# Peeling in the software-pipeline step driver `run_steps`, and the chunk handshake of the sync engine on the general path

A Trainium2 kernel in raw Bass, reviewed for correctness before it was run.

## The reference

~~~python
import numpy as np
import jax
import jax.numpy as jnp
def _softmax(x, axis=-1):
    return jax.nn.softmax(x, axis=axis)
def _gelu(x):
    return jax.nn.gelu(x, approximate=True)
def _silu(x):
    return jax.nn.silu(x)
def _sigmoid(x):
    return jax.nn.sigmoid(x)
def _layernorm(x, axis=-1, eps=1e-05):
    m = jnp.mean(x, axis=axis, keepdims=True)
    v = jnp.var(x, axis=axis, keepdims=True)
    return (x - m) / jnp.sqrt(v + eps)
def _scatter_add(tgt, idx, src, axis=0):
    return tgt.at[idx].add(src)
def _segment_sum(src, seg, n):
    return jax.ops.segment_sum(src, seg, n)
kernel_name = 'mk_gnn_resnorm_d1_gnn_r64_036fb8'
def setup_inputs(seed: int=0):
    np.random.seed(seed)
    _w = jnp.asarray
    def _rec_inputs():
        import jax
        import jax.numpy as jnp
        _gk = jax.random.key(seed)
        x = -0.0002117 + 1 * jax.random.normal(jax.random.fold_in(_gk, 1), (50000, 512), jnp.float32)
        _s = jax.random.randint(jax.random.fold_in(_gk, 2), (6250,), 0, 50000, jnp.int32)
        _d = jax.random.randint(jax.random.fold_in(_gk, 3), (6250,), 0, 50000, jnp.int32)
        _loop = jnp.arange(50000, dtype=jnp.int32)
        src = jnp.concatenate([_s, _d, _loop])
        dst = jnp.concatenate([_d, _s, _loop])
        _o = jnp.argsort(dst, stable=True)
        src = src[_o]
        dst = dst[_o]
        return (x, src, dst)
    x, src, dst = _rec_inputs()
    def _L0_gnn_setup():
        import jax, jax.numpy as jnp
        import numpy as np
        N_NODES = 50000
        N_EDGES = 1500000
        D = 512
        LN_EPS = 1e-05
        def _layer_norm(x, gamma, beta):
            mu = jnp.mean(x, axis=-1, keepdims=True)
            var = jnp.mean(jnp.square(x - mu), axis=-1, keepdims=True)
            return (x - mu) * jax.lax.rsqrt(var + LN_EPS) * gamma + beta
        key = jax.random.key(seed)
        ks = jax.random.split(key, 8)
        scale = 1.0 / np.sqrt(D)
        return {'node_feature': jax.random.normal(ks[0], (N_NODES, D), dtype=jnp.float32), 'edge_index': jax.random.randint(ks[1], (2, N_EDGES), 0, N_NODES, dtype=jnp.int32), 'W_l': jax.random.uniform(ks[2], (D, D), jnp.float32, -scale, scale), 'b_l': jnp.zeros((D,), jnp.float32), 'W_r': jax.random.uniform(ks[3], (D, D), jnp.float32, -scale, scale), 'gamma': jnp.ones((D,), jnp.float32), 'beta': jnp.zeros((D,), jnp.float32)}
    _L0_gnn_all = _L0_gnn_setup()
    _L0_gnn_in = {k: v for k, v in _L0_gnn_all.items() if k in ('W_l', 'b_l', 'W_r', 'gamma', 'beta')}
    del _L0_gnn_all
    return {'x': x, 'src': src, 'dst': dst, 'L0_gnn_W_l': _L0_gnn_in['W_l'], 'L0_gnn_b_l': _L0_gnn_in['b_l'], 'L0_gnn_W_r': _L0_gnn_in['W_r'], 'L0_gnn_gamma': _L0_gnn_in['gamma'], 'L0_gnn_beta': _L0_gnn_in['beta']}
def reference(x, src, dst, L0_gnn_W_l, L0_gnn_b_l, L0_gnn_W_r, L0_gnn_gamma, L0_gnn_beta):
    import jax
    import jax.numpy as jnp
    def _L0_gnn_ref(node_feature, edge_index, W_l, b_l, W_r, gamma, beta):
        import jax, jax.numpy as jnp
        import numpy as np
        N_NODES = 50000
        N_EDGES = 1500000
        D = 512
        LN_EPS = 1e-05
        def _layer_norm(x, gamma, beta):
            mu = jnp.mean(x, axis=-1, keepdims=True)
            var = jnp.mean(jnp.square(x - mu), axis=-1, keepdims=True)
            return (x - mu) * jax.lax.rsqrt(var + LN_EPS) * gamma + beta
        n = node_feature.shape[0]
        residual = node_feature
        h = _layer_norm(node_feature, gamma, beta)
        src, dst = (edge_index[0], edge_index[1])
        summed = jax.ops.segment_sum(h[src], dst, num_segments=n)
        cnt = jax.ops.segment_sum(jnp.ones((src.shape[0],), h.dtype), dst, num_segments=n)
        mean = summed / jnp.maximum(cnt, 1.0)[:, None]
        out = mean @ W_l.T + b_l + h @ W_r.T
        out = jax.nn.relu(out)
        return out + residual
    edge_index = jnp.stack([src, dst])
    x = _layernorm(x + _L0_gnn_ref(x, edge_index, L0_gnn_W_l, L0_gnn_b_l, L0_gnn_W_r, L0_gnn_gamma, L0_gnn_beta), axis=-1)
    return x
_drawn_inputs = setup_inputs
def setup_inputs(seed=0):
    import zlib
    import numpy as np
    out = dict(_drawn_inputs(seed))
    spreads = {'L0_gnn_b_l': (0.0, 0.1), 'L0_gnn_gamma': (1.0, 0.2), 'L0_gnn_beta': (0.0, 0.28)}
    factors = {}
    for name, (base, spread) in spreads.items():
        noise = np.random.default_rng([zlib.crc32(name.encode()), seed]).standard_normal(out[name].shape)
        drawn = base * np.exp(spread * noise) if base else spread * noise
        out[name] = jnp.asarray(drawn.astype(out[name].dtype))
    for name, factor in factors.items():
        out[name] = (out[name] * factor).astype(out[name].dtype)
    return out
~~~

## The kernel before

This version passed the check below.

Parts that the change does not touch are left out, as marked.

~~~python
import concourse.bass as bass
from concourse import mybir
from contextlib import ExitStack
LANES = 128
PAIR = 2
UNROLL = 6
FIRST = 4
WINDOW = 128
STRIDE = 120
RUN = WINDOW - STRIDE + 1
FAR = 1 << 20
class Step:
    def __init__(self, at, total, reg=None):
        self.at, self.total, self.reg = at, total, reg
    def plus(self, k):
        return Step(self.at + k, self.total, self.reg)
    def exists(self):
        return self.reg is not None or 0 <= self.at < self.total
    def times(self, m, k):
        if self.reg is None:
            return m * self.at + k
        return self.reg * (m * UNROLL) + (m * self.at + k)
    def slot(self, n):
        return self.at % n
    def turn(self, n, m=1, k=0):
        if self.reg is None:
            return m * (self.at // n) + k
        return self.reg * (m * (UNROLL // n)) + (m * (self.at // n) + k)
def run_steps(eng, total, ahead, behind, body):
    loops = max(total - 1 - ahead - FIRST, 0) // UNROLL
    for at in range(-ahead, FIRST):
        body(Step(at, total))
    if loops:
        with eng.Fori(0, loops) as reg:
            for u in range(UNROLL):
                body(Step(FIRST + u, total, reg))
    for at in range(FIRST + UNROLL * loops, total + behind):
        body(Step(at, total))
def gnn_kernel(nc, x, src, dst, w_l, b_l, w_r, gamma, beta, out):
    f32, f32r, i32 = mybir.dt.float32, mybir.dt.float32r, mybir.dt.int32
    ALU, ACT, AX = mybir.AluOpType, mybir.ActivationFunctionType, mybir.AxisListType
    N, D = x.shape
    E = src.shape[0]
    KC = D // LANES
    EPS = 1e-5
    GROUP = PAIR * LANES
    NG = -(-N // GROUP)
    P = max(p for p in range(1, LANES + 1) if E % p == 0)
    C = E // P
    MORE = max(E - N, 0)
    NA = max(-(-MORE // (PAIR * STRIDE)), 1)
    ROWS = NA * PAIR * STRIDE + WINDOW
    BODIES = NG // UNROLL
    PER_BODY = -(-C // BODIES)
    QUOTA = [PER_BODY * (u + 1) // UNROLL - PER_BODY * u // UNROLL for u in range(UNROLL)]
    CPAD = PER_BODY * -(-NG // UNROLL)
    SUMW = D + 4
    NT = -(-N // LANES)
    SROWS = LANES * -(-(N + LANES) // LANES)
    dense = nc.dram_tensor("dense_edges", (ROWS, 3), i32, kind="Internal").ap()
    sums = nc.dram_tensor("pass_b_sums", (N, D), f32, kind="Internal").ap()
    table = nc.dram_tensor("sum_table", (SROWS, SUMW), f32, kind="Internal").ap()
    ctx = ExitStack()
    with ctx:
        def sb(name, shape, dt=f32):
            return ctx.enter_context(nc.sbuf_tensor(name, shape, dt))
        def sem(name):
            return ctx.enter_context(nc.semaphore(name))
        wl_hi, wl_lo = sb("wl_hi", [LANES, KC, D], f32r), sb("wl_lo", [LANES, KC, D], f32r)
        wr_hi, wr_lo = sb("wr_hi", [LANES, KC, D], f32r), sb("wr_lo", [LANES, KC, D], f32r)
        ws_hi, ws_lo = sb("ws_hi", [LANES, KC, D], f32r), sb("ws_lo", [LANES, KC, D], f32r)
        bias_l, bias_r, bias_s = sb("bias_l", [LANES, D]), sb("bias_r", [LANES, D]), sb("bias_s", [LANES, D])
        ident, ones = sb("ident", [LANES, LANES]), sb("ones", [LANES, LANES])
        eps1, eps4 = sb("eps1", [LANES, 1]), sb("eps4", [LANES, 1])
        X = sb("x_rows", [LANES, UNROLL, PAIR, D])
        G = sb("src_rows", [LANES, 2, PAIR, D])
        ZX = sb("z_rows", [LANES, 2, PAIR, D])
        ZG = sb("z_src", [LANES, 2, PAIR, D])
        XT = sb("z_T", [LANES, 2, PAIR, D])
        T = sb("sums", [LANES, 2, PAIR, D])
        XH, XL = sb("z_T_hi", [LANES, 2, PAIR, D], f32r), sb("z_T_lo", [LANES, 2, PAIR, D], f32r)
        SH, SL = sb("mean_T_hi", [LANES, D], f32r), sb("mean_T_lo", [LANES, D], f32r)
        Y = sb("y_rows", [LANES, 2, PAIR, D])
        O = sb("out_rows", [LANES, 2, PAIR, D])
        SEL = sb("same_dst", [LANES, 2, PAIR, LANES])
        DB = sb("dst_wide", [LANES, 2, PAIR, LANES])
        def stats(name):
            return (sb(name + "_bn", [LANES, 2, PAIR, 6]), sb(name + "_mv", [LANES, 2, PAIR, 2]),
                    sb(name + "_sd", [LANES, 2, PAIR]), sb(name + "_rs", [LANES, 2, PAIR]),
                    sb(name + "_nm", [LANES, 2, PAIR]))
        xs, gs, ys = stats("xst"), stats("gst"), stats("yst")
        IDX = sb("edge_idx", [LANES, UNROLL, PAIR, 3], i32)
        NID = sb("node_idx", [LANES, UNROLL, PAIR], i32)
        DCF = sb("dst_f", [LANES, UNROLL, PAIR])
        CNT, RC = sb("count", [LANES, UNROLL, PAIR]), sb("rcount", [LANES, UNROLL, PAIR])
        slot_far = sb("slot_far", [LANES, PAIR])
        lane_no = sb("lane_no", [LANES, 1])
        earlier = sb("earlier", [LANES, LANES])
        e_d, e_s = sb("e_dst", [P, C], i32), sb("e_src", [P, C], i32)
        e_next, e_prev = sb("e_next", [P, C], i32), sb("e_prev", [P, C], i32)
        e_run, e_no = sb("e_run", [P, C], i32), sb("e_no", [P, C], i32)
        f_a, f_b, f_v = sb("f_a", [P, C]), sb("f_b", [P, C]), sb("f_v", [P, C])
        f_nl = sb("f_nl", [P, C])
        v_sum = sb("v_sum", [P, 1])
        flag = sb("flag", [1, 1], i32)
        REC = sb("records", [P, CPAD, 4], i32)
        STG = sb("rec_stage", [P, UNROLL, max(QUOTA), 4], i32)
        tail_rec = sb("tail_rec", [1, (ROWS - MORE) * 3], i32)
        gcol, bcol = sb("gamma_col", [LANES, KC]), sb("beta_col", [LANES, KC])
        blrow = sb("bl_row", [1, D])
        S2 = sb("sum_rows", [LANES, SUMW])
        bwide = T[:, 1, :, :].rearrange("p t (k c) -> p (t k) c", c=LANES)
        PT = [ctx.enter_context(nc.psum_tensor(f"pT{t}", [LANES, D], f32)) for t in range(PAIR)]
        PS = [ctx.enter_context(nc.psum_tensor(f"pS{t}", [LANES, D], f32)) for t in range(PAIR)]
        PL = [ctx.enter_context(nc.psum_tensor(f"pL{t}", [LANES, D], f32)) for t in range(PAIR)]
        PR = [ctx.enter_context(nc.psum_tensor(f"pR{t}", [LANES, D], f32)) for t in range(PAIR)]
        PZ = [PL, PR]
        s_w, s_edges, s_small = sem("weights_in"), sem("edges_in"), sem("small_in")
        s_pad, s_id0, s_const = sem("edge_pads_set"), sem("ident_zeroed"), sem("constants_set")
        s_wT, s_wdone, s_bias, s_setup = sem("weights_T"), sem("weights_split"), sem("bias_psum"), sem("setup_done")
        s_chain, s_viol, s_flagp, s_flag = sem("dve_setup_chain"), sem("violations"), sem("flag_psum"), sem("flag_set")
        s_passed = sem("waits_passed")
        s_tail, s_pool0 = sem("tail_written"), sem("pool_setup_chain")
        b_ld = [sem(f"b_x_in{i}") for i in range(UNROLL)]
        b_st = [sem(f"b_out_stored{i}") for i in range(2)]
        b_ts = [sem(f"b_sums_stored{i}") for i in range(2)]
        b_bn, b_var, b_sd, b_rs, b_nm = (sem("b_x_" + n) for n in ("bn", "var", "sd", "rs", "nm"))
        b_zn, b_T, b_xt, b_hi, b_lo, b_z = (sem("b_" + n) for n in ("z_rows", "z_T_psum", "z_T", "hi", "lo", "product"))
        b_t, b_y, b_ybn, b_yvar, b_ysd, b_yrs, b_ynm, b_out = (
            sem("b_" + n) for n in ("biased", "y", "y_bn", "y_var", "y_sd", "y_rs", "y_nm", "out"))
        b_stage = sem("b_records_staged")
        b_sc = [sem(f"b_scattered{i}") for i in range(UNROLL)]
        a_idx = [sem(f"a_idx_in{i}") for i in range(UNROLL)]
        a_gx = [sem(f"a_x_gathered{i}") for i in range(UNROLL)]
        a_gg = [sem(f"a_src_gathered{i}") for i in range(UNROLL)]
        a_gt = [sem(f"a_sums_gathered{i}") for i in range(2)]
        a_st = [sem(f"a_out_scattered{i}") for i in range(2)]
        a_bn, a_var, a_sd, a_rs, a_nm = (sem("a_in_" + n) for n in ("bn", "var", "sd", "rs", "nm"))
        a_prep, a_D, a_sel, a_cnt, a_cnt1, a_rc = (
            sem("a_" + n) for n in ("dst_ready", "dst_psum", "same_dst", "cnt", "cnt1", "rcount"))
        a_nx, a_zx, a_zg, a_U, a_hi, a_lo, a_z = (
            sem("a_" + n) for n in ("in_mean_rs", "z_rows", "z_src", "diff_sum_T", "hi", "lo", "product"))
        a_t1, a_y, a_ybn, a_yvar, a_ysd, a_yrs, a_ynm, a_out = (
            sem("a_" + n) for n in ("total", "y", "y_bn", "y_var", "y_sd", "y_rs", "y_nm", "out"))
        g_zero, g_ld, g_gat, g_add = sem("g_zeroed"), sem("g_edges_in"), sem("g_gathered"), sem("g_added")
        g_dve, g_act, g_pe = sem("g_dve"), sem("g_act"), sem("g_pe")
        g_in, g_st = sem("g_rows_in"), sem("g_stored")
        block = ctx.enter_context(nc.Block())
        def wide(ap, n):
            return ap.to_broadcast([ap.shape[0], n])
        def node_rows(dram, s):
            if s.reg is None:
                base = min(s.at * GROUP, N - GROUP)
                rows = dram[base:base + GROUP, :]
            else:
                rows = dram[bass.ds(s.times(GROUP, 0), GROUP), :]
            return rows.rearrange("(p t) d -> p t d", t=PAIR)
        def windows(s):
            def one(t):
                if s.reg is None:
                    b = s.at * PAIR * STRIDE + t * STRIDE
                    return dense[b:b + WINDOW, :]
                return dense[bass.ds(s.times(PAIR * STRIDE, t * STRIDE), WINDOW), :]
            return [one(t) for t in range(PAIR)]
        def b_done(eng):
            for i in range(2):
                eng.wait_ge(b_st[i], 16 * len(range(i, NG, 2)))
                eng.wait_ge(b_ts[i], 16 * len(range(i, NG, 2)))
        def wait_alone(eng, semaphore, value):
            eng.wait_ge(semaphore, value)
            eng.sem_inc(s_passed, 1)
        def when_fast(eng, fast, general):
            eng.wait_ge(s_flag, 1)
            bad = eng.value_load(flag[0:1, 0:1], min_val=0, max_val=4 * E)
            with eng.If(bad == 0):
                fast()
            with eng.Else():
                general()
        EDGE_DVE, EDGE_ACT, EDGE_PE = 17, 2, 2
        T_DVE, T_ACT, T_PE = 16, 5, 2
        def CHUNK_DVE(k, n):
            return k * EDGE_DVE + n
        def CHUNK_ACT(k, n):
            return k * EDGE_ACT + n
        def CHUNK_PE(k, n):
            return k * EDGE_PE + n
        def TILE_DVE(i, n):
            return i * T_DVE + (C * EDGE_DVE + n)
        def TILE_ACT(i, n):
            return i * T_ACT + (C * EDGE_ACT + n)
        def TILE_PE(i, n):
            return i * T_PE + (C * EDGE_PE + n)
        @block.sync
        def _(sp):
            sp.dma_start(G[:, :, :, :].rearrange("p a b d -> p (a b) d"),
                         w_l.rearrange("(k p) i -> p k i", p=LANES)).then_inc(s_w, 16)
            sp.dma_start(ZG[:, :, :, :].rearrange("p a b d -> p (a b) d"),
                         w_r.rearrange("(k p) i -> p k i", p=LANES)).then_inc(s_w, 16)
            sp.dma_start(gcol[:, :], gamma.rearrange("(k p) -> p k", p=LANES),
                         allow_slow_non_contiguous=True).then_inc(s_small, 16)
            sp.dma_start(bcol[:, :], beta.rearrange("(k p) -> p k", p=LANES),
                         allow_slow_non_contiguous=True).then_inc(s_small, 16)
            sp.dma_start(blrow[0:1, :], b_l.rearrange("(a d) -> a d", a=1)).then_inc(s_small, 16)
            sp.dma_start(e_d[:, :], dst.rearrange("(p c) -> p c", c=C)).then_inc(s_edges, 16)
            sp.dma_start(e_s[:, :], src.rearrange("(p c) -> p c", c=C)).then_inc(s_edges, 16)
            sp.wait_ge(s_pad, 1)
            for shifted, k in ((e_next, 1), (e_run, RUN + 1)):
                sp.dma_start(shifted[0:P - 1, :],
                             dst[k:k + (P - 1) * C].rearrange("(p c) -> p c", c=C)).then_inc(s_edges, 16)
                sp.dma_start(shifted[P - 1:P, 0:C - k],
                             dst[k + (P - 1) * C:E].rearrange("(p c) -> p c", p=1)).then_inc(s_edges, 16)
            sp.dma_start(e_prev[1:P, :], dst[C - 1:E - 1].rearrange("(p c) -> p c", c=C)).then_inc(s_edges, 16)
            sp.dma_start(e_prev[0:1, 1:C], dst[0:C - 1].rearrange("(p c) -> p c", p=1)).then_inc(s_edges, 16)
            def b_load(s):
                if s.plus(-UNROLL).exists():
                    sp.wait_ge(b_y, s.plus(-UNROLL).times(PAIR, PAIR))
                sp.dma_start(X[:, s.slot(UNROLL), :, :], node_rows(x, s)).then_inc(b_ld[s.slot(UNROLL)], 16)
            def b_store_sums(s):
                sp.wait_ge(b_t, s.times(PAIR, PAIR))
                if s.at == NG - 1:
                    sp.wait_ge(b_ts[s.plus(-1).slot(2)], s.plus(-1).turn(2, 16, 16))
                sp.dma_start(node_rows(sums, s), T[:, s.slot(2), :, :]).then_inc(b_ts[s.slot(2)], 16)
            def b_store(s):
                sp.wait_ge(b_out, s.times(PAIR, PAIR))
                if s.at == NG - 1:
                    sp.wait_ge(b_st[s.plus(-1).slot(2)], s.plus(-1).turn(2, 16, 16))
                sp.dma_start(node_rows(out, s), O[:, s.slot(2), :, :]).then_inc(b_st[s.slot(2)], 16)
            def step_b(s):
                if s.plus(5).exists():
                    b_load(s.plus(5))
                if s.plus(-2).exists():
                    b_store(s.plus(-2))
                if s.exists():
                    b_store_sums(s)
            def step_a(s):
                n = s.plus(4)
                if n.exists():
                    old = n.plus(-UNROLL)
                    if old.exists():
                        wait_alone(sp, a_gt[old.slot(2)], old.turn(2, 16 * PAIR, 16 * PAIR))
                    for t, rows in enumerate(windows(n)):
                        sp.dma_start(IDX[:, n.slot(UNROLL), t, :], rows).then_inc(a_idx[n.slot(UNROLL)], 16)
            def fast():
                sp.wait_ge(s_pool0, 2)
                sp.dma_start(dense[MORE:ROWS, :].rearrange("(a r) c -> a (r c)", a=1),
                             tail_rec[0:1, :]).then_inc(s_tail, 16)
                run_steps(sp, NG, 5, 2, step_b)
                b_done(sp)
                sp.wait_ge(s_tail, 16)
                for u in range(UNROLL):
                    sp.wait_ge(b_sc[u], 16 * QUOTA[u] * len(range(u, NG, UNROLL)))
                run_steps(sp, NA, 4, 1, step_a)
                for i in range(2):
                    sp.wait_ge(a_st[i], 16 * PAIR * len(range(i, NA, 2)))
            def general():
                sp.wait_ge(s_setup, 1)
                sp.wait_ge(s_pool0, 2)
                zero = S2[:, :]
                with sp.Fori(0, SROWS // LANES) as i:
                    sp.dma_start(table[bass.ds(i * LANES, LANES), :], zero).then_inc(g_zero, 16)
                sp.wait_ge(g_zero, 16 * (SROWS // LANES))
                with sp.Fori(0, C) as k:
                    sp.wait_ge(g_add, k * 16)
                    sp.dma_start(IDX[0:P, 0, 0, 0:1],
                                 src[bass.ds(k * P, P)].rearrange("(p c) -> p c", c=1)).then_inc(g_ld, 16)
                    sp.dma_start(IDX[0:P, 0, 0, 1:2],
                                 dst[bass.ds(k * P, P)].rearrange("(p c) -> p c", c=1)).then_inc(g_ld, 16)
                sp.wait_ge(g_add, 16 * C)
                def tile(i, base):
                    sp.dma_start(X[:, 0, 0, :], x[base, :]).then_inc(g_in, 16)
                    sp.dma_start(S2[:, :], table[base, :]).then_inc(g_in, 16)
                    sp.wait_ge(g_act, TILE_ACT(i, 5))
                    sp.dma_start(out[base, :], O[:, 0, 0, :]).then_inc(g_st, 16)
                    wait_alone(sp, g_st, i * 16 + 16)
                with sp.Fori(0, NT - 1) as i:
                    tile(i, bass.ds(i * LANES, LANES))
                tile(NT - 1, slice(N - LANES, N))
            when_fast(sp, fast, general)
        @block.gpsimd
        def _(pool):
            pool.memset(ident[:, :], 0.0).then_inc(s_id0, 1)
            pool.memset(ones[:, :], 1.0)
            pool.memset(earlier[:, :], 1.0).then_inc(s_id0, 1)
            pool.wait_ge(s_id0, 2)
            pool.affine_select(out=ident[:, :], in_=ident[:, :], compare_op=ALU.not_equal, fill=1.0,
                               base=0, pattern=[[-1, LANES]], channel_multiplier=1)
            pool.affine_select(out=earlier[:, :], in_=earlier[:, :], compare_op=ALU.is_gt, fill=0.0,
                               base=0, pattern=[[-1, LANES]], channel_multiplier=1)
            pool.iota(e_no[:, :], pattern=[[1, C]], base=0, channel_multiplier=C)
            pool.iota(IDX[:, 0, 0, 0:1], pattern=[[0, 1]], base=0, channel_multiplier=1).then_inc(s_const, 1)
            pool.memset(tail_rec[:, :], FAR)
            pool.memset(STG[:, :, :, :], 0).then_inc(s_pool0, 1)
            pool.memset(S2[:, :], 0.0).then_inc(s_pool0, 1)
            def b_scatter(s):
                q, u = QUOTA[s.slot(UNROLL)], s.slot(UNROLL)
                if not q:
                    return
                col = s.turn(UNROLL, PER_BODY, sum(QUOTA[:u]))
                if s.plus(-UNROLL).exists():
                    pool.wait_ge(b_sc[u], s.turn(UNROLL, 16 * q))
                cols = slice(col, col + q) if s.reg is None else bass.ds(col, q)
                pool.tensor_copy(STG[:, u, 0:q, :], REC[:, cols, :]).then_inc(b_stage, 1)
                wait_alone(pool, b_stage, s.times(1, 1))
                for j in range(q):
                    pool.indirect_dma_start(
                        out=dense[:, :], out_offset=bass.IndirectOffsetOnAxis(ap=STG[:, u, j, 3:4], axis=0),
                        in_=STG[:, u, j, 0:3], in_offset=None,
                        bounds_check=ROWS - 1, oob_is_err=False).then_inc(b_sc[u], 16)
            def step_b(s):
                if s.exists():
                    b_scatter(s)
                n = s.plus(1)
                if n.exists():
                    for t in range(PAIR):
                        pool.wait_ge(b_hi, n.times(PAIR, t + 1))
                        if s.plus(-1).exists():
                            pool.wait_ge(b_z, s.plus(-1).times(PAIR, t + 1))
                        pool.tensor_tensor(XL[:, n.slot(2), t, :], XT[:, n.slot(2), t, :],
                                           XH[:, n.slot(2), t, :].bitcast(f32), ALU.subtract).then_inc(b_lo, 1)
            def gather(to, rows, idx, done):
                pool.indirect_dma_start(out=to, out_offset=None, in_=rows,
                                        in_offset=bass.IndirectOffsetOnAxis(ap=idx, axis=0),
                                        bounds_check=N - 1, oob_is_err=False).then_inc(done, 16)
            def step_a(s):
                n = s.plus(3)
                if n.exists():
                    pool.wait_ge(a_idx[n.slot(UNROLL)], n.turn(UNROLL, 16 * PAIR, 16 * PAIR))
                    if n.plus(-UNROLL).exists():
                        pool.wait_ge(a_y, n.plus(-UNROLL).times(PAIR, PAIR))
                    if s.plus(1).exists() and (s.reg is not None or s.at >= -1):
                        wait_alone(pool, a_zg, s.plus(1).times(PAIR, PAIR))
                    for t in range(PAIR):
                        gather(G[:, n.slot(2), t, :], x[:, :], IDX[:, n.slot(UNROLL), t, 0:1], a_gg[n.slot(UNROLL)])
                        gather(X[:, n.slot(UNROLL), t, :], x[:, :], IDX[:, n.slot(UNROLL), t, 1:2], a_gx[n.slot(UNROLL)])
                m = s.plus(1)
                if m.exists():
                    if s.plus(-1).exists():
                        wait_alone(pool, a_t1, s.plus(-1).times(PAIR, PAIR))
                    for t in range(PAIR):
                        gather(T[:, m.slot(2), t, :], sums[:, :], IDX[:, m.slot(UNROLL), t, 1:2], a_gt[m.slot(2)])
                y = s.plus(-1)
                if y.exists():
                    for t in range(PAIR):
                        wait_alone(pool, a_out, y.times(PAIR, t + 1))
                        pool.indirect_dma_start(
                            out=out[:, :], out_offset=bass.IndirectOffsetOnAxis(ap=NID[:, y.slot(UNROLL), t:t + 1], axis=0),
                            in_=O[:, y.slot(2), t, :], in_offset=None,
                            bounds_check=N - 1, oob_is_err=False).then_inc(a_st[y.slot(2)], 16)
            def fast():
                pool.wait_ge(s_setup, 1)
                run_steps(pool, NG, 5, 2, step_b)
                b_done(pool)
                run_steps(pool, NA, 4, 1, step_a)
            def general():
                pool.wait_ge(s_setup, 1)
                with pool.Fori(0, C) as k:
                    wait_alone(pool, g_ld, k * 32 + 32)
                    gather(G[0:P, 0, 0, :], x[:, :], IDX[0:P, 0, 0, 0:1], g_gat)
                    wait_alone(pool, g_dve, CHUNK_DVE(k, EDGE_DVE))
                    pool.indirect_dma_start(
                        out=table[:, :], out_offset=bass.IndirectOffsetOnAxis(ap=NID[0:P, 0, 0:1], axis=0),
                        in_=S2[0:P, :], in_offset=None, bounds_check=SROWS - 1, oob_is_err=True,
                        compute_op=ALU.add).then_inc(g_add, 16)
            when_fast(pool, fast, general)
        @block.vector
        def _(dve):
            v = nc.vector
            links = [0]
            def link(ins):
                links[0] += 1
                ins.then_inc(s_chain, 1)
                dve.wait_ge(s_chain, links[0])
            v.memset(e_next[:, :], N)
            v.memset(e_prev[:, :], -1)
            v.memset(e_run[:, :], N).then_inc(s_pad, 1)
            v.memset(eps1[:, :], EPS)
            v.memset(eps4[:, :], EPS / 4)
            v.memset(REC[:, :, :], FAR)
            dve.wait_ge(s_edges, 16 * 8)
            dve.wait_ge(s_const, 1)
            link(v.tensor_tensor(f_a[:, :], e_next[:, :], e_d[:, :], ALU.subtract))
            v.tensor_scalar(f_nl[:, :], f_a[:, :], 0.0, None, ALU.is_equal)
            link(v.tensor_scalar(f_b[:, :], f_a[:, :], 1.0, None, ALU.is_equal))
            link(v.tensor_tensor(f_v[:, :], f_nl[:, :], f_b[:, :], ALU.add))
            link(v.tensor_scalar(f_v[:, :], f_v[:, :], -1.0, 1.0, ALU.mult, ALU.add))
            link(v.tensor_tensor(f_a[:, :], e_s[:, :], e_d[:, :], ALU.not_equal))
            link(v.tensor_tensor(f_a[:, :], f_a[:, :], f_b[:, :], ALU.mult))
            link(v.tensor_tensor(f_v[:, :], f_v[:, :], f_a[:, :], ALU.add))
            link(v.tensor_tensor(f_a[:, :], e_run[:, :], e_d[:, :], ALU.is_equal))
            link(v.tensor_tensor(f_v[:, :], f_v[:, :], f_a[:, :], ALU.add))
            link(v.tensor_scalar(f_a[0:1, 0:1], e_d[0:1, 0:1], 0.0, None, ALU.not_equal))
            link(v.tensor_tensor(f_v[0:1, 0:1], f_v[0:1, 0:1], f_a[0:1, 0:1], ALU.add))
            v.reduce_sum(v_sum[:, :], f_v[:, :], AX.X).then_inc(s_viol, 1)
            v.tensor_copy(REC[:, 0:C, 0], e_s[:, :])
            v.tensor_copy(REC[:, 0:C, 1], e_d[:, :])
            link(v.tensor_tensor(f_a[:, :], e_prev[:, :], e_d[:, :], ALU.is_equal))
            link(v.tensor_scalar(f_a[:, :], f_a[:, :], float(FAR), None, ALU.mult))
            link(v.tensor_tensor(REC[:, 0:C, 2], f_a[:, :], e_d[:, :], ALU.add))
            link(v.tensor_scalar(f_nl[:, :], f_nl[:, :], float(-FAR), float(FAR), ALU.mult, ALU.add))
            link(v.tensor_tensor(f_a[:, :], e_no[:, :], e_d[:, :], ALU.subtract))
            link(v.tensor_tensor(REC[:, 0:C, 3], f_a[:, :], f_nl[:, :], ALU.add))
            v.tensor_copy(lane_no[:, :], IDX[:, 0, 0, 0:1]).then_inc(s_viol, 1)
            dve.wait_ge(s_viol, 2)
            for t in range(PAIR):
                link(v.tensor_scalar(slot_far[:, t:t + 1], lane_no[:, :], float(STRIDE), float(FAR),
                                     ALU.is_ge, ALU.mult))
            dve.wait_ge(s_flagp, 1)
            v.tensor_copy(flag[:, :], PT[0][0:1, 0:1]).then_inc(s_flag, 1)
            dve.wait_ge(s_small, 48)
            for k in range(KC):
                v.tensor_copy(bwide[:, k, :], wide(bcol[:, k:k + 1], LANES))
            link(v.tensor_scalar(gcol[:, :], gcol[:, :], 0.5, None, ALU.mult))
            raw = (Y, O)
            scaled = (XT, ZX)
            for w in range(2):
                for k in range(KC):
                    bank = (PS, PL, PR, PT)[k][w]
                    dve.wait_ge(s_wT, w * KC + k + 1)
                    v.tensor_copy(raw[w][:, k // PAIR, k % PAIR, :], bank[:, :])
                    v.tensor_scalar(scaled[w][:, k // PAIR, k % PAIR, :], bank[:, :], gcol[:, k:k + 1], None,
                                    ALU.mult).then_inc(s_wdone, 1)
            def flat(b):
                return b[:, :, :, :].rearrange("p a b d -> p (a b) d")
            dve.wait_ge(s_wdone, 2 * KC)
            link(v.tensor_tensor(flat(G), flat(scaled[0]), flat(scaled[1]), ALU.add))
            for full, hi, lo in ((flat(scaled[0]), wl_hi, wl_lo), (flat(scaled[1]), wr_hi, wr_lo),
                                 (flat(G), ws_hi, ws_lo)):
                link(v.tensor_copy(hi[:, :, :], full))
                v.tensor_tensor(lo[:, :, :], full, hi[:, :, :].bitcast(f32), ALU.subtract)
            dve.wait_ge(s_bias, 1)
            v.tensor_scalar(bias_l[:, :], PS[0][:, :], 0.5, None, ALU.mult)
            link(v.tensor_scalar(bias_r[:, :], PL[0][:, :], 0.5, None, ALU.mult))
            v.memset(SEL[:, :, :, :], 0.0)
            link(v.memset(G[:, :, :, :], 0.0))
            v.tensor_tensor(bias_s[:, :], bias_l[:, :], bias_r[:, :], ALU.add).then_inc(s_setup, 1)
            def reciprocal(st, s, sd_ready, done, per=1, n=0):
                wait_alone(dve, sd_ready, s.times(per, n + 1))
                return v.reciprocal(st[3][:, s.slot(2), :], st[2][:, s.slot(2), :]).then_inc(done, 1)
            def minus_mean(st, s, rs_done, done, per=1, n=0, sign=1):
                dve.wait_ge(rs_done, s.times(per, n + 1))
                v.scalar_tensor_tensor(out=st[4][:, s.slot(2), :], in0=st[1][:, s.slot(2), :, 0], scalar=float(-sign),
                                       in1=st[3][:, s.slot(2), :], op0=ALU.mult, op1=ALU.mult).then_inc(done, 1)
            def y_stats(s, t, y_done, bn_done):
                dve.wait_ge(y_done, s.times(PAIR, t + 1))
                v.bn_stats(ys[0][:, s.slot(2), t, :], Y[:, s.slot(2), t, :]).then_inc(bn_done, 1)
            def y_aggr(s, t, bn_done, var_done):
                wait_alone(dve, bn_done, s.times(PAIR, t + 1))
                v.bn_aggr(ys[1][:, s.slot(2), t, :], ys[0][:, s.slot(2), t, :]).then_inc(var_done, 1)
            def step_b(s):
                n, e = s.plus(3), s.plus(-1)
                slot = s.slot(2)
                def total(t):
                    dve.wait_ge(b_z, s.times(PAIR, t + 1))
                    if s.plus(-2).exists() and t == 0:
                        dve.wait_ge(b_ts[slot], s.turn(2, 16))
                    v.tensor_tensor(T[:, slot, t, :], PZ[slot][t][:, :], bias_s[:, :], ALU.add).then_inc(b_t, 1)
                def rectified(t):
                    if s.plus(-2).exists():
                        dve.wait_ge(b_out, s.plus(-2).times(PAIR, t + 1))
                    dve.wait_ge(b_t, s.times(PAIR, t + 1))
                    v.scalar_tensor_tensor(out=Y[:, slot, t, :], in0=T[:, slot, t, :], scalar=0.0,
                                           in1=X[:, s.slot(UNROLL), t, :], op0=ALU.max, op1=ALU.add).then_inc(b_y, 1)
                def x_stats(t):
                    if t == 0:
                        dve.wait_ge(b_ld[n.slot(UNROLL)], n.turn(UNROLL, 16, 16))
                        if s.plus(1).exists():
                            dve.wait_ge(b_zn, s.plus(1).times(PAIR, PAIR))
                    v.bn_stats(xs[0][:, n.slot(2), t, :], X[:, n.slot(UNROLL), t, :]).then_inc(b_bn, 1)
                if s.exists():
                    total(0)
                if e.exists():
                    reciprocal(ys, e, b_ysd, b_yrs)
# ... lines 473 to 476 left out
                if s.exists():
                    total(1)
                if n.exists():
                    x_stats(0)
# ... lines 481 to 500 left out
            def step_a(s):
# ... lines 502 to 555 left out
                for t in range(PAIR):
# ... lines 557 to 568 left out
                    if s.exists():
                        dve.wait_ge(a_t1, s.times(PAIR, t + 1))
                        v.scalar_tensor_tensor(out=y, in0=y, scalar=0.0, in1=X[:, s.slot(UNROLL), t, :],
                                               op0=ALU.max, op1=ALU.add).then_inc(a_y, 1)
                        y_stats(s, t, a_y, a_ybn)
                    if t == 0 and n.exists():
# ... lines 575 to 583 left out
            def general():
                def count(at):
                    seen = [0]
                    def then(ins):
                        seen[0] += 1
                        ins.then_inc(g_dve, 1)
                        wait_alone(dve, g_dve, at(seen[0]))
                    return then, seen
                with dve.Fori(0, C) as k:
# ... lines 593 to 618 left out
                def tile(i):
# ... lines 620 to 622 left out
                    then(v.bn_aggr(xs[1][:, 0, 0, :], xs[0][:, 0, 0, :]))
                    then(v.tensor_scalar(CNT[:, 0, 0:1], S2[:, D:D + 1], 1.0, None, ALU.max))
                    then(v.reciprocal(RC[:, 0, 0:1], CNT[:, 0, 0:1]))
                    then(v.tensor_scalar(CNT[:, 0, 1:2], S2[:, D:D + 1], 1.0, None, ALU.min))
# ... lines 627 to 639 left out
                    then(v.scalar_tensor_tensor(out=Y[:, 0, 0, :], in0=Y[:, 0, 0, :], scalar=0.0,
                                                in1=X[:, 0, 0, :], op0=ALU.max, op1=ALU.add))
                    then(v.bn_stats(ys[0][:, 0, 0, :], Y[:, 0, 0, :]))
                    then(v.bn_aggr(ys[1][:, 0, 0, :], ys[0][:, 0, 0, :]))
# ... lines 644 to 851 left out
_INS = ["x", "src", "dst", "L0_gnn_W_l", "L0_gnn_b_l", "L0_gnn_W_r", "L0_gnn_gamma", "L0_gnn_beta"]
def kernel(**inputs):
# ... lines 854 to 859 left out
    for name in _INS:
        a = _np.ascontiguousarray(inputs[name])
        arrays[f"in_{name}"] = a
        args.append(nc.dram_tensor(f"in_{name}", a.shape, _mybir.dt.from_np(a.dtype), kind="ExternalInput").ap())
    shape = arrays["in_x"].shape
    result = nc.dram_tensor("result", shape, _mybir.dt.float32, kind="ExternalOutput").ap()
# ... lines 866 to 869 left out
~~~

## The change

`run_steps` now peels `UNROLL` steps before its hardware loop instead of four, so every look-back of up to six steps made inside the loop names a step that really ran. No wait in the loop then compares a semaphore with zero or with a negative count. On the general path the sync engine now loads a chunk's edges and waits at the end of that trip for the chunk's accumulation. This replaces the wait for the previous chunk at the top of the trip and the separate wait after the loop.

~~~diff
--- before.py
+++ after.py
@@ -3,9 +3,8 @@
 from contextlib import ExitStack
 LANES = 128
 PAIR = 2
 UNROLL = 6
-FIRST = 4
 WINDOW = 128
 STRIDE = 120
 RUN = WINDOW - STRIDE + 1
 FAR = 1 << 20
@@ -26,16 +25,16 @@
         if self.reg is None:
             return m * (self.at // n) + k
         return self.reg * (m * (UNROLL // n)) + (m * (self.at // n) + k)
 def run_steps(eng, total, ahead, behind, body):
-    loops = max(total - 1 - ahead - FIRST, 0) // UNROLL
-    for at in range(-ahead, FIRST):
+    loops = max(total - 1 - ahead - UNROLL, 0) // UNROLL
+    for at in range(-ahead, UNROLL):
         body(Step(at, total))
     if loops:
         with eng.Fori(0, loops) as reg:
             for u in range(UNROLL):
-                body(Step(FIRST + u, total, reg))
-    for at in range(FIRST + UNROLL * loops, total + behind):
+                body(Step(UNROLL + u, total, reg))
+    for at in range(UNROLL + UNROLL * loops, total + behind):
         body(Step(at, total))
 def gnn_kernel(nc, x, src, dst, w_l, b_l, w_r, gamma, beta, out):
     f32, f32r, i32 = mybir.dt.float32, mybir.dt.float32r, mybir.dt.int32
     ALU, ACT, AX = mybir.AluOpType, mybir.ActivationFunctionType, mybir.AxisListType
@@ -259,14 +258,13 @@
                 with sp.Fori(0, SROWS // LANES) as i:
                     sp.dma_start(table[bass.ds(i * LANES, LANES), :], zero).then_inc(g_zero, 16)
                 sp.wait_ge(g_zero, 16 * (SROWS // LANES))
                 with sp.Fori(0, C) as k:
-                    sp.wait_ge(g_add, k * 16)
                     sp.dma_start(IDX[0:P, 0, 0, 0:1],
                                  src[bass.ds(k * P, P)].rearrange("(p c) -> p c", c=1)).then_inc(g_ld, 16)
                     sp.dma_start(IDX[0:P, 0, 0, 1:2],
                                  dst[bass.ds(k * P, P)].rearrange("(p c) -> p c", c=1)).then_inc(g_ld, 16)
-                sp.wait_ge(g_add, 16 * C)
+                    wait_alone(sp, g_add, k * 16 + 16)
                 def tile(i, base):
                     sp.dma_start(X[:, 0, 0, :], x[base, :]).then_inc(g_in, 16)
                     sp.dma_start(S2[:, :], table[base, :]).then_inc(g_in, 16)
                     sp.wait_ge(g_act, TILE_ACT(i, 5))
~~~

## The check

The check is the build for the chip, then a run in the instruction-level simulator with its race detector on. The run must end, and the outputs must be finite and agree with the reference within bounds. The ways it can end:

A. it passes
B. a data race: two accesses to the same memory (SBUF, PSUM or DRAM) that nothing orders, a PSUM bank conflict among them
C. a semaphore race: a wait that different increments can meet, or an increment or clear that is not ordered with a wait and can change what the wait sees
D. deadlock or hang: instructions wait on each other for ever, whether the build finds the cycle, the simulator stops, or the run times out
E. NaN or inf turns up in an output or on the way
F. wrong values: finite, but they differ from the reference by more than the check allows
G. a read of memory that was never written or still holds another tile's data, or an access out of bounds
H. the build refuses the kernel: no space, an operand or instruction that the hardware rules do not allow, or a check of the builder such as low-precision accumulation
I. the chip stops the program with an error

## The review, before the run

Sizes: N = 50000, E = 62500, so NG = 196, P = 125, C = 500, MORE = 12500, NA = 53 and ROWS = 12848. PER_BODY is 16, QUOTA is [2, 3, 3, 2, 3, 3] and CPAD is 528.

**Coverage of steps.** For the 196 groups with `ahead` 5, `loops` is (196-1-5-6)//6 = 30. The peel runs -5..5, the loop 6..185, and the tail 186..197. For the 53 windows with `ahead` 4, `loops` is 42//6 = 7. The peel runs -4..5, the loop 6..47, and the tail 48..53. Each step runs once and in the old order.

**Look-ahead in the loop.** `exists()` is always true with a register, so the deepest look-ahead must be real. 185+5 = 190 stays below 195, and 47+4 = 51 stays below 52. The clamped last group, `min(s.at * GROUP, N - GROUP)`, therefore stays in static code. `if s.at == NG - 1` cannot match in the loop, where `at` is a small base offset.

**Look-back in the loop.** Six is the deepest visible distance. In `b_scatter`, `pool.wait_ge(b_sc[u], s.turn(UNROLL, 16 * q))` used to ask for 0 at steps 4 and 5. Those steps are now static and correctly skip the wait, because it is the first use of `STG[:, u]`. At step 6 the wait is 16·q, exactly the scatters of step 0. No real ordering edge is lost.

**Slots and counts.** `slot` uses `at % n` with n of 2 or 6. Both divide 6, so adding 6·reg changes no slot, and moving the base from 4 to 6 keeps parity. PSUM pairs and double buffers alternate as before. `turn` and `times` give reg·6/n plus the base quotient, which is exact for any base. For example, `old.turn(2, 16 * PAIR, 16 * PAIR)` at loop step 6 has `old` at 4, giving 96: three uses of 32 each.

**Bounds of dynamic slices.**
- Node rows end at 29·1536 + 16·256 + 256 = 48896, below 50000.
- Windows end at 6·1440 + 15·240 + 120 + 128 = 12488, below 12848.
- Record columns end at 29·16 + 16 + 16 = 496 in the loop and 522 in the tail, below CPAD, which is 528.

**Phase boundary.** The final waits `16 * QUOTA[u] * len(range(u, NG, UNROLL))` and `b_done` count steps and do not depend on the peel. `dense` and `sums` are complete before the second phase reads them.

**DMA semaphores.** The Trainium skill's DMA page warns that two transfers in flight on one semaphore can satisfy a wait early. The per-slot semaphores and reuse waits are unchanged in dynamic order, so no new overlap appears.

**General path.** The old trip k began with `sp.wait_ge(g_add, k * 16)`. The new trip ends with `wait_alone(sp, g_add, k * 16 + 16)`. Loads of chunk k+1 still follow g_add = 16(k+1), so `IDX` is not overwritten while chunk k uses it. Trip 499 waits for 8000, which is the removed `16 * C`, so the `table` reads still follow the last accumulation.

There is no cycle. Pool needs `g_ld` at 32k+32, which both loads supply before sync blocks. The extra `s_passed` increments have no visible waiter. The register expression has the form already used in `wait_alone(sp, g_st, i * 16 + 16)`.

These inputs have one self-loop per node, sorted last for each destination. A destination with 11 edges is vanishingly unlikely, so `bad == 0` selects the fast path.

**Numerics and space.** No operand, dtype or buffer changes. A few more static steps are emitted per engine.

**Least trusted.** The left-out step bodies of VectorE, ScalarE and TensorE deserve the least trust. A test there on `s.reg` could behave differently at steps 4, 5 and 186..189 of the groups and at steps 4, 5, 46 and 47 of the windows, and a use of the removed name `FIRST` would fail the build. Apart from the look-back in `b_scatter`, every visible test of this kind, such as `s.reg is not None or s.at >= -1`, leads to the same result both ways.

Chances: A 93%, B 2%, C 2%, D 1%, E 0.3%, F 0.7%, G 0.3%, H 0.5%, I 0.2%.

Forecast: A.

## The result

The version passed the check.

## Which parts matter

Each of these was run through the same check:

- the change without its part at lines 7 to 7 (from `FIRST = 4`) of the kernel before: passed the check
- the change without its part at lines 263 to 263 (from `sp.wait_ge(g_add, k * 16)`) of the kernel before: passed the check
- the change without its part at lines 268 to 268 (from `sp.wait_ge(g_add, 16 * C)`) of the kernel before: passed the check

## Why

The change has two separate halves, and the runs bear on them differently.

**`run_steps`.** Three places must agree on the peel: `range(-ahead, UNROLL)`, `Step(UNROLL + u, total, reg)` and `range(UNROLL + UNROLL * loops, total + behind)`. They do. For 196 groups the loop now takes 30 trips over steps 6 to 185; before, it took 31 trips over 4 to 189. For 53 windows both versions take 7 trips, and the loop moves from steps 4..45 to 6..47. Every step still runs once, in the same order.

`Step` keeps an absolute position, so `slot` returns `self.at % n` for the true step whatever the loop's base, because 6 is a multiple of both ring sizes, 2 and 6. `turn` and `times` then give the same counts for a step as before. Among the groups, steps 4, 5 and 186 to 189 only trade a register form for a static form; among the windows, steps 4 and 5 do so, and steps 46 and 47 go the other way.

The one visible difference is in `b_scatter`. At steps 4 and 5, `if s.plus(-UNROLL).exists():` is now false, so `pool.wait_ge(b_sc[u], s.turn(UNROLL, 16 * q))` is dropped. That wait asked for 0, so it ordered nothing.

The risk on the far side is look-ahead, since `exists()` always holds with a register. The trip count must be computed from the larger peel. Had the formula kept 4, the loop would have taken 31 trips and reached step 191. `b_load(s.plus(5))` at step 190 would then read group 195 unclamped, rows 49920 to 50175 of a 50000-row tensor. At step 191 it would read group 196, which does not exist. As written the deepest load inside the loop is group 190.

The build traces every body. The version with `FIRST` removed built and passed, so no left-out line that runs during the build uses that name. The run that restores `FIRST = 4` only puts back a constant that nothing uses. The two other pieces of the `run_steps` edit were not run apart.

**The general path.** Sync loads chunk k, then waits in `wait_alone(sp, g_add, k * 16 + 16)`. The pool's accumulation for chunk k follows its wait for `g_ld` at 32k+32 and for `CHUNK_DVE(k, EDGE_DVE)`. So the next load into `IDX` comes after the VectorE work that `CHUNK_DVE` counts and after the accumulation itself. That this work waits for the gather, which also reads `IDX`, lies in left-out lines. Trip 499 waits for 8000, the same as the removed `16 * C`, so the `table` reads stay ordered. A wait of `k * 16` there would let the next loads overwrite `IDX` in use. The wait of `k * 16 + 16` placed above the loads would hang: sync would wait for an accumulation whose pool side waits for those loads.

The part runs show that this order was barely tested. Without the part at line 263 both waits stand, one of them redundant. Without the part at line 268 the wait inside the loop is gone, going by where the diff places the added line. Sync could then issue all 500 trips of loads into one `IDX` slot, yet that run passed as well.

The likely explanation is that the inputs take the fast path. Each destination's run ends in its self-loop, destinations rise by 0 or 1, and a run of 11 is very improbable, so `bad == 0` should hold. That the general branch never executed is an inference; no message states it. A run with inputs that force the general branch was not run, so its correctness here rests on reading.

## On a chip

The simulator pass probably exercised only the fast branch, so the general path's handshake would be first tested on a chip by inputs that make `bad` nonzero; this rests on the code and on the part run at line 268. On the DMA side, the Trainium skill's "DMA: Bandwidth & Descriptors" page states that only the full completion count means the data has landed, and the visible waits touched here ask for full multiples of 16. The page also warns that two transfers in flight on one semaphore can meet such a count early; here sync loads chunk k+1 after the full count of chunk k, so one accumulation at a time raises `g_add`.

## The review in hindsight

The forecast was right. The deciding step was the last loop step plus its look-ahead, "185+5 = 190 stays below 195, and 47+4 = 51 stays below 52", together with the finding that the dropped `b_sc` wait at steps 4 and 5 had asked for 0. For the visible code, those two lines close the near and far ends of the new peel.

The review also said that `bad == 0` selects the fast path, which fits the part run at line 268. It stopped short of the consequence: a pass would then say almost nothing about the edited handshake, so its argument there stands on reading alone.

Its doubt about a left-out use of `FIRST` is settled by the build. Its doubt about left-out tests on `s.reg` is settled only as far as the passing run goes.

## What to carry to other kernels

When the peel of a software pipeline changes, recompute the trip count and check both ends with numbers: the deepest look-back at the first loop step and the deepest look-ahead at the last. Keep ring positions tied to the absolute step, with the unroll a multiple of every ring size, so that moving the loop's base cannot change a slot. When an edit lies in a branch chosen at run time, find out whether the check's inputs enter it: here the version that lacked the wait inside the loop passed too, so a pass did not vouch for that wait.
